# A change to a kernel

A Trainium2 kernel in raw Bass. Each change is traced through the code before it is run; then its result is given, and at the end why.

## The inputs

The reference program's inputs, by name, type and shape:

~~~text
x: float32 [8, 128, 256]
ctx_2048: float32 [8, 128, 256]
mask_SxS2_bc0: bool [128, 128]
mask_BxS2_bk0: bool [8, 128]
g_xattn: float32 [1]
g_ffn: float32 [1]
L0_xattn_Wq: float32 [256, 256]
L0_xattn_bq: float32 [256]
L0_xattn_Wk: float32 [64, 256]
L0_xattn_bk: float32 [64]
L0_xattn_Wv: float32 [64, 256]
L0_xattn_bv: float32 [64]
L0_xattn_Wo: float32 [256, 256]
L0_xattn_bo: float32 [256]
L0_ffn_router_w: float32 [256, 16]
L0_ffn_gate_w: float32 [16, 256, 96]
L0_ffn_up_w: float32 [16, 256, 96]
L0_ffn_down_w: float32 [16, 96, 256]
~~~

## The kernel

This version passes the check below. Parts that the changes do not touch are left out, as marked.

~~~python
import numpy as np
from contextlib import ExitStack
import concourse.bass as bass
from concourse import mybir
P = 128
NB = 8
L = 128
NT = NB * L
D = 256
DC = D // P
HD = 8
G = 8
R = 4
GH = G // 2
QR = GH * HD
NQ = 2
TH = NT // NQ
TPH = NB // NQ
E = 16
F = 96
EPS = 1e-5
BIG = float(2 ** 100)
SCALE = 1.0 / float(np.sqrt(np.float32(HD)))
VW = 32
KR = 3 * QR + 2 * G
KZ = 3
LEAD = 12
PRE = 9
CH = NB * G
FT = E * F // P
WR = 3
GUC = 2 * DC * P
C_ID, C_G, C_IOTA, C_EPS, C_MH, C_ONE, C_N = 0, 128, 144, 160, 168, 176, 180
F32 = mybir.dt.float32
F32R = mybir.dt.float32r
BF16 = mybir.dt.bfloat16
U8 = mybir.dt.uint8
U32 = mybir.dt.uint32
ALU = mybir.AluOpType
ACT = mybir.ActivationFunctionType
X = mybir.AxisListType.X
def shape_constants():
    c = np.zeros((P, C_N), np.float32)
    p = np.arange(P)[:, None]
    g = np.arange(G)[None, :]
    c[:, C_ID:C_ID + P] = np.eye(P)
    score = (p % QR // HD == g % GH) & (p < 3 * QR)
    maxima = ((p - 3 * QR) % G == g) & (p >= 3 * QR) & (p < KR)
    c[:, C_G:C_G + G] = score | maxima
    c[:, C_IOTA:C_IOTA + E] = np.arange(E)
    c[:, C_EPS:C_EPS + NB] = EPS
    c[:, C_MH:C_MH + NB] = -0.5
    c[:, C_ONE] = 1.0
    return c
def expert_rows():
    e = np.arange(2 * E)[:, None] % E
    return (np.arange(FT * P)[None, :] // F == e).astype(np.bool_)
def build(nc, x, ctx_in, m_qk, m_pad, g_x, g_f, Wq, bq, Wk, bk, Wv, bv, Wo, bo, Rw, Gw, Uw, Dw, consts, pick, out):
    es = ExitStack()
    with es:
        def sb(name, shape, dt=F32):
            return es.enter_context(nc.sbuf_tensor(name, shape, dt))
        def sem(name):
            return es.enter_context(nc.semaphore(name))
        cst = sb("cst", [P, C_N])
        ident = cst[:, C_ID:C_ID + P]
        ident_b = sb("ident_b", [P, P], BF16)
        x_sb = sb("x_sb", [P, NB, D])
# ... lines 69 to 74 left out
        NQW, NKW = DC * D, DC * P
# ... lines 76 to 83 left out
        NBC = 2 * R + 3
# ... lines 85 to 98 left out
        tg = sb("tg", [P, 2])
# ... lines 100 to 109 left out
        aT = [sb(f"aT{i}", [P, DC, L], F32R) for i in range(2)]
        s16 = vT
        sn = sb("sn", [P, NB, E])
        top = sb("top", [P, NB, 8])
        topi = sb("topi", [P, NB, 8], U32)
        topf = sb("topf", [P, NB, 8])
        dif = sb("dif", [P, NB])
        e2 = sb("e2", [P, NB])
        den2 = sb("den2", [P, NB])
        w1 = sb("w1", [P, NB])
        w2 = sb("w2", [P, NB])
        cb1 = sb("cb1", [P, NB, E])
        cb2 = sb("cb2", [P, NB, E])
        comb = sb("comb", [P, NB, E])
        p_flat = pT[:].rearrange("p h j n -> p (h j n)")
        q_flat = q4[:].rearrange("p h r n -> p (h r n)")
        act_g = p_flat[:, 0:2 * TH].rearrange("p (s n) -> p s n", s=2)
        h_su = p_flat[:, 2 * TH:4 * TH].rearrange("p (s n) -> p s n", s=2)
        h_all = p_flat[:, 4 * TH:5 * TH]
        hh = q_flat[:, 0:2 * TH].rearrange("p (s n) -> p s n", s=2)
        hl = q_flat[:, 2 * TH:4 * TH].rearrange("p (s n) -> p s n", s=2)
        c2 = sb("c2", [P, NB, 2, E], F32R)
        pick_n = sb("pick_n", [2 * E, FT * P], U8)
        pick_r = w_t[:, 0:FT * P]
        cwT = w_t[:, FT * P:FT * P + NT]
        zero = sb("zero", [P, 1])
        def gu_view(t, flat):
            return t[:].rearrange(flat)[:, 0:WR * GUC].rearrange("p (s m c f) -> p s m c f", s=WR, m=2, c=DC)
        raw_gu = gu_view(c_sb, "p b d -> p (b d)")
        w_gu = [gu_view(t, "p c n -> p (c n)") for t in cT]
        raw_d = padf[:, 0:WR * D].rearrange("p (s n) -> p s n", s=WR)
        w_d = [sb(f"w_d{i}", [P, WR, D], F32R) for i in range(2)]
        bank = [es.enter_context(nc.psum_tensor(f"bank{i}", [P, 512], F32)) for i in range(8)]
# ... lines 143 to 150 left out
        xb_ok = sem("xb_ok")
        kz_ok = sem("kz_ok")
        pick_ok = sem("pick_ok")
        var_ok = sem("var_ok")
        rstd_ok = sem("rstd_ok")
        xn_ok = sem("xn_ok")
        brow_ok = sem("brow_ok")
        d_k4 = [sem(f"d_k4_{h}") for h in range(NQ)]
        d_q4 = [[sem(f"d_q4_{h}_{r}") for r in range(R)] for h in range(NQ)]
        job_done = sem("job_done")
        job_hi = sem("job_hi")
        job_lo = sem("job_lo")
        v_ok = sem("v_ok")
        mt_ok = sem("mt_ok")
        s_done = sem("s_done")
        max_ok = sem("max_ok")
        m_parts = sem("m_parts")
        st_done = sem("st_done")
        p_done = sem("p_done")
        pv_done = sem("pv_done")
        o_ok = sem("o_ok")
        masks_f = sem("masks_f")
        rw_ok = sem("rw_ok")
        vec = sem("vec")
        tg_ok = sem("tg_ok")
        dif_ok, e2_ok, c2_ok = sem("dif_ok"), sem("e2_ok"), sem("c2_ok")
        w_ok = sem("w_ok")
        g_done = sem("g_done")
        u_done = sem("u_done")
        u_free = sem("u_free")
        a_ok = sem("a_ok")
        h_ok = sem("h_ok")
        y_done = sem("y_done")
        fin_ok = sem("fin_ok")
        PHASE_A = [("wkv",), ("c", 0, 0), ("c", 0, 1), ("wq",), ("x", 0, 0), ("x", 0, 1), ("bias",), ("kv", 0),
                   ("q", 0, 0), ("q", 0, 1), ("MT", 0)]
        AT_SLOT = {("vn", 0): 0, ("c", 1, 0): 1, ("c", 1, 1): 2, ("wo",): 3, ("x", 1, 0): 5, ("x", 1, 1): 6,
                   ("kv", 1): 8, ("q", 1, 0): 9, ("q", 1, 1): 11, ("vn", 1): 16}
        NORM_SLOT = {}
        for b in range(NB):
            if b:
                AT_SLOT["MT", b] = G * b - 3
            at = (7, 10, 12, 14, 18, 19) if b < NB - 1 else (7, 9, 11, 13, 15, 16)
            for j, k in zip((("TO", b, 0), ("TO", b, 1), ("AT", b), ("WO", b), None, ("YT", b)), at):
                if j:
                    AT_SLOT[j] = G * b + k
                else:
                    NORM_SLOT[b] = G * b + k
        ROUTE = {"SC": (48, 74), "SN": (49, 75), "best": (51, 76), "exp": (52, 77), "weights": (53, 77),
                 "experts": (54, 78), "CT": (56, 79)}
        for k in ("SC", "SN", "CT"):
            for h in range(NQ):
                AT_SLOT[k, h] = ROUTE[k][h]
        ORDER = [(t, h) for h in range(NQ) for t in range(WR)] + [(t, h) for t in range(WR, FT) for h in range(NQ)]
        LASTN = {t: max(n for n, (u, _) in enumerate(ORDER) if u == t) for t in range(FT)}
        UP_SLOT = {0: 64, 1: 66, 2: 70, 3: 75, 4: 77}
        CB_SLOT = {0: 66, 1: 69, 2: 73, 3: 80}
        DOWN_SLOT = {0: 68, 1: 71, 2: 76}
        SLOTS = 82
        for n, s in CB_SLOT.items():
            AT_SLOT["CB", n] = s
        LATER = sorted(AT_SLOT, key=lambda j: AT_SLOT[j])
        LATER += [("CB", n) for n in range(len(CB_SLOT), len(ORDER))]
        JOBS = PHASE_A + LATER
        NA = len(PHASE_A)
        jn = {j: n for n, j in enumerate(JOBS)}
        ALL = (0, 1, 2, 3)
        hn, count = {}, 0
        for j in JOBS:
            if j[0] in ("wkv", "wq", "wo", "c", "x", "kv", "q", "AT", "YT"):
                hn[j] = count
                count += 4 if j[0] == "q" else 1
        ln = {j: n for n, j in enumerate(j for j in JOBS if j[0] != "MT")}
        def emptied(j):
            return (mt_ok, j[1] + 1) if j[0] == "MT" else (job_lo, ln[j] + 1)
        BANK = {j: 2 + n % 6 if n < NA - 1 else 6 + n % 2 for n, j in enumerate(JOBS)}
        def jbank(j):
            return bank[BANK[j]]
        def before(j):
            same = [k for k in JOBS[:jn[j]] if BANK[k] == BANK[j]]
            return same[-1] if same else None
        def issued(s):
            return PRE if s < 0 else min(CH, PRE + 2 * (s + 1), LEAD + s + 1)
        def ahead(s):
            return range(issued(s - 1), issued(s))
        def jobs_at(s):
            return [j for j in LATER if AT_SLOT.get(j) == s]
        def takes_at(s):
            return ([(j, (2, 3)) for j in jobs_at(s - 2) if j[0] == "q"] +
                    [(j, (0, 1) if j[0] == "q" else ALL) for j in jobs_at(s - 1)])
        def toks(t):
            return slice(t * L, (t + 1) * L)
        def half(h):
            return slice(h * TH, (h + 1) * TH)
        def pieces(t):
            out_, at = [], P * t
            while at < P * (t + 1):
                e = at // F
                n = min((e + 1) * F, P * (t + 1)) - at
                out_.append((e, at - e * F, at - e * F + n, at - P * t))
                at += n
            return out_
        block = es.enter_context(nc.Block())
        @block.sync
        def _(sp):
# ... lines 256 to 258 left out
            for hf in range(2):
                sp.dma_start(bperm[hf * R:(hf + 1) * R, 0:QR].rearrange("r (g d) -> r g d", g=GH),
                             bq.rearrange("(h g r d) -> h r g d", h=2, g=GH, r=R)[hf]).then_inc(d_b, 16)
            sp.dma_start(bperm[2 * R:2 * R + 2, 0:QR], bk.rearrange("(h n) -> h n", h=2)).then_inc(d_b, 16)
            sp.dma_start(bperm[NBC - 1:NBC, :].rearrange("a (u n) -> a u n", u=2),
                         bv.rearrange("(a n) -> a n", a=1).unsqueeze(1).to_broadcast([1, 2, 64])).then_inc(d_b, 16)
            sp.dma_start(gate[:, 0:1], g_x.rearrange("(a n) -> a n", a=1).to_broadcast([P, 1])).then_inc(d_gate, 16)
            sp.dma_start(gate[:, 1:2], g_f.rearrange("(a n) -> a n", a=1).to_broadcast([P, 1])).then_inc(d_gate, 16)
            sp.dma_start(bo_b[:], bo.rearrange("(a n) -> a n", a=1).to_broadcast([P, D])).then_inc(d_bo, 16)
            sp.dma_start(pad_u[:], m_pad.rearrange("(a b) k -> a (b k)", a=1).to_broadcast([P, NB * L])).then_inc(d_mask, 16)
            sp.dma_start(mqk_u[:], m_qk).then_inc(d_mask, 16)
            def copy_keys(h):
                sp.wait_ge(job_hi, hn["kv", h] + 1)
                sp.dma_start(k4[QR:2 * QR, :, half(h)].bitcast(F32), k4[0:QR, :, half(h)].bitcast(F32)).then_inc(d_k4[h], 16)
            def copy_queries(h):
                for r in range(R):
                    sp.wait_ge(job_hi, hn["q", h, r // 2] + 2 * (r % 2 + 1))
                    sp.dma_start(q4[2 * QR:3 * QR, :, r, half(h)].bitcast(F32),
                                 q4[0:QR, :, r, half(h)].bitcast(F32)).then_inc(d_q4[h][r], 16)
# ... lines 278 to 281 left out
            sp.dma_start(wo_n[:], Wo.rearrange("(o p) d -> p o d", p=P)).then_inc(d_wo, 16)
            sp.dma_start(rw_n[:], Rw.rearrange("(c p) e -> p c e", p=P)).then_inc(d_rw, 16)
            sp.dma_start(pick_n[:], pick).then_inc(d_pick, 16)
            copy_keys(0)
            copy_queries(0)
            sp.wait_ge(job_done, jn["c", 1, 1] + 1)
            sp.wait_ge(mask_ok, 1)
            for t in range(FT):
                if t >= WR:
                    sp.wait_ge(w_ok, t - WR + 1)
                s = t % WR
                for m, W in enumerate((Gw, Uw)):
                    for e, f0, f1, at in pieces(t):
                        sp.dma_start(raw_gu[:, s, m, :, at:at + f1 - f0],
                                     W[e, :, f0:f1].rearrange("(c p) f -> p c f", p=P)).then_inc(d_raw[s], 16)
                sp.dma_start(raw_d[:, s], Dw.rearrange("e f d -> (e f) d")[t * P:(t + 1) * P]).then_inc(d_raw[s], 16)
                if t == WR - 1:
                    copy_keys(1)
                    copy_queries(1)
# ... lines 301 to 308 left out
        def _(pool):
            n_own = [0]
            def step(ins):
                n_own[0] += 1
                ins.then_inc(pool_step, 1)
                pool.wait_ge(pool_step, n_own[0])
            def inverse_deviation(k, t0, n):
                pool.wait_ge(var_ok, k + 1)
                step(pool.tensor_tensor(vare[:, t0:t0 + n], mv[:, t0:t0 + n, 1], cst[:, C_EPS:C_EPS + n], ALU.add))
                pool.tensor_tensor(rstd[:, t0:t0 + n], vare[:, t0:t0 + n], cst[:, C_MH:C_MH + n],
                                   ALU.pow).then_inc(rstd_ok, 1)
            pool.memset(k4[:].bitcast(F32), 1.0)
            pool.memset(zero[:], 0.0).then_inc(pool_init, 1)
            pool.memset(vz[:], 0.0).then_inc(pool_init, 1)
            pool.wait_ge(d_cst, 16)
# ... lines 324 to 328 left out
            def separate_keys(b):
                if b >= KZ:
                    pool.wait_ge(st_done, G * (b - KZ + 1))
                s = b % KZ
                for hf in range(2):
                    g = slice(GH * hf, GH * (hf + 1))
                    ins = pool.tensor_tensor(
                        kz[0:KR, s, g],
                        k4[0:KR, hf, toks(b)].bitcast(F32).unsqueeze(1).to_broadcast([KR, GH, L]),
                        cst[0:KR, C_G + GH * hf:C_G + GH * (hf + 1)].unsqueeze(2).to_broadcast([KR, GH, L]), ALU.mult)
                    ins.then_inc(kz_ok, 1)
            pool.wait_ge(masks_f, 2)
            pool.tensor_tensor(cmask[:], padf[:].rearrange("p (b k) -> p b k", b=NB),
                               mqk[:].unsqueeze(1).to_broadcast([P, NB, L]), ALU.add).then_inc(mask_ok, 1)
            pool.wait_ge(*emptied(("kv", 0)))
            pool.wait_ge(d_k4[0], 16)
            separate_keys(0)
# ... lines 346 to 349 left out
            pool.wait_ge(d_bo, 16)
            step(pool.tensor_tensor(bo_b[:], bo_b[:], tg[:, 0:1].to_broadcast([P, D]), ALU.mult))
            pool.wait_ge(d_x, 32)
            pool.tensor_tensor(xb_sb[:], x_sb[:], bo_b[:].unsqueeze(1).to_broadcast([P, NB, D]), ALU.add).then_inc(xb_ok, 1)
            def split_weights(t):
                s = t % WR
                pool.wait_ge(d_raw[s], raw_count[t])
                if t == 0:
                    pool.wait_ge(job_done, jn["kv", 1] + 1)
                if t >= WR:
                    pool.wait_ge(y_done, 2 * (LASTN[t - WR] + 1))
                gu = raw_gu[:, s]
                pool.tensor_tensor(w_gu[0][:, s], gu, zero[:].unsqueeze(2).unsqueeze(3).to_broadcast([P, 2, DC, P]), ALU.add)
                step(pool.tensor_tensor(w_d[0][:, s], raw_d[:, s], zero[:].to_broadcast([P, D]), ALU.add))
                pool.tensor_tensor(w_gu[1][:, s], gu, w_gu[0][:, s].bitcast(F32), ALU.subtract)
                pool.tensor_tensor(w_d[1][:, s], raw_d[:, s], w_d[0][:, s].bitcast(F32), ALU.subtract).then_inc(w_ok, 1)
            for b in range(NB):
                if b + KZ < NB:
                    if b + KZ == TPH:
                        pool.wait_ge(*emptied(("kv", 1)))
                        pool.wait_ge(d_k4[1], 16)
                    separate_keys(b + KZ)
                if b == 1:
                    pool.memset(rw[0][:].bitcast(F32), 0.0)
                    pool.memset(rw[1][:].bitcast(F32), 0.0).then_inc(pool_init, 1)
                    pool.wait_ge(job_done, jn["q", 1, 1] + 1)
                    step(pool.memset(w_t[:, 0:FT * P + NT].bitcast(F32), 0.0))
                    pool.wait_ge(d_pick, 16)
                    pool.tensor_copy(pick_r[0:2 * E], pick_n[:]).then_inc(pick_ok, 1)
                if b in (3, 4, 5):
                    split_weights(b - 3)
                inverse_deviation(NQ + b, b, 1)
            for t in range(WR, FT):
                split_weights(t)
        @block.scalar
        def _(sc):
            sc.dma_start(cst[:], consts).then_inc(d_cst, 16)
            sc.dma_start(wkv_n[0:64, :], Wk).then_inc(d_wkv, 16)
            sc.dma_start(wkv_n[64:128, :], Wv).then_inc(d_wkv, 16)
            def high(j, parts=ALL):
                sc.wait_ge(job_done, jn[j] + 1)
                ps, k = jbank(j), j[0]
                if k == "wkv":
# ... lines 393 to 401 left out
                elif k == "kv":
                    if j[1] == 0:
                        sc.wait_ge(pool_init, 1)
                    for hf in range(2):
                        ins = nc.scalar.activation(k4[0:QR, hf, half(j[1])], ps[QR * hf:QR * (hf + 1), :],
# ... lines 407 to 414 left out
                elif k == "MT":
                    rows = slice(3 * QR, KR)
                    src = ps[rows, :].rearrange("p (r q) -> p r q", r=R)
                    nc.scalar.copy(q4[rows, 0, :, toks(j[1])], src)
                    nc.scalar.copy(q4[rows, 1, :, toks(j[1])], src).then_inc(mt_ok, 1)
                    return
                elif k == "AT":
                    if j[1]:
                        sc.wait_ge(job_done, jn["WO", j[1] - 1] + 1)
                    ins = nc.scalar.copy(aT[0][:], ps[:, 0:D].rearrange("p (c q) -> p c q", c=DC))
                elif k == "YT":
                    ins = nc.scalar.copy(xT[0][:, :, toks(j[1])], ps[:, 0:D].rearrange("p (c q) -> p c q", c=DC))
                ins.then_inc(job_hi, 1)
            def take_values(h):
                nc.scalar.activation(vT[64:128, half(h)], jbank(("kv", h))[64:128, :], ACT.Identity,
                                     bias=bias[64:128, NBC - 1:NBC]).then_inc(v_ok, 1)
            for j in PHASE_A:
                if j == ("kv", 0):
                    sc.wait_ge(d_gate, 32)
                    nc.scalar.activation(tg[:], gate[:], ACT.Tanh).then_inc(tg_ok, 1)
                    sc.wait_ge(*emptied(("bias",)))
                if j in hn:
                    high(j)
            take_values(0)
            high(("MT", 0))
            def copy_o(b, hf):
                sc.wait_ge(pv_done, 2 * b + hf + 1)
                if b:
                    sc.wait_ge(job_done, jn["TO", b - 1, hf] + 1)
                nc.scalar.copy(o_sb[:, hf], bank[4 + hf][:]).then_inc(o_ok, 1)
            def silu(n):
                sc.wait_ge(g_done, n + 1)
                if n >= 2:
                    sc.wait_ge(u_free, n - 1)
                nc.scalar.activation(act_g[:, n % 2], bank[0][:], ACT.Silu).then_inc(a_ok, 1)
            for s in range(SLOTS):
                if s < CH:
                    b, i = s // G, s % G
                    sc.wait_ge(st_done, s + 1)
                    if b and i % 4 == 0:
                        sc.wait_ge(pv_done, 2 * (b - 1) + i // 4 + 1)
                    nc.scalar.activation(pT[:, i // 4, i % 4, :], bank[2 + s % 2][:], ACT.Exp,
                                         scale=SCALE).then_inc(p_done, 1)
                for j, parts in takes_at(s):
                    if j in hn or j[0] == "MT":
                        high(j, parts)
                    if j == ("kv", 1):
                        take_values(1)
                if s % G == 6 and s < CH:
                    copy_o(s // G, 0)
                if s % G == 1 and G < s < CH + G:
                    copy_o(s // G - 1, 1)
                for h in range(NQ):
                    if s == ROUTE["exp"][h]:
                        sc.wait_ge(dif_ok, h + 1)
                        t = slice(h * TPH, (h + 1) * TPH)
                        nc.scalar.activation(e2[:, t], dif[:, t], ACT.Exp).then_inc(e2_ok, 1)
                for n, at in UP_SLOT.items():
                    if s == at + 1:
                        silu(n)
            for n in range(len(UP_SLOT), len(ORDER)):
                silu(n)
        @block.vector
        def _(ve):
            n_own = [0]
            def own(ins):
                n_own[0] += 1
                return ins.then_inc(vec, 1)
            def settle():
                ve.wait_ge(vec, n_own[0])
            def statistics(t0, n):
                for t in range(t0, t0 + n):
                    own(nc.vector.bn_stats(stats[:, t], x_sb[:, t]))
                settle()
                for t in range(t0, t0 + n):
                    ins = nc.vector.bn_aggr(mv[:, t], stats[:, t])
                ins.then_inc(var_ok, 1)
            def normalise(k, t0, n):
                ve.wait_ge(rstd_ok, k + 1)
                for t in range(t0, t0 + n):
                    ins = nc.vector.tensor_scalar(xn[:, t], x_sb[:, t], mv[:, t, 0:1], rstd[:, t:t + 1],
                                                  ALU.subtract, ALU.mult)
                ins.then_inc(xn_ok, 1)
            def minus(dst, ps, hi):
                return nc.vector.tensor_tensor(dst, ps, hi.bitcast(F32), ALU.subtract)
            def minus_biased(dst, ps, col, hi):
                return nc.vector.scalar_tensor_tensor(dst, ps, col, hi.bitcast(F32), ALU.add, ALU.subtract)
            def take(j, parts=ALL):
# ... lines 503 to 526 left out
                    ve.wait_ge(pool_init, 3)
                    ins = nc.vector.tensor_copy(vz[:, j[1] * TPH:(j[1] + 1) * TPH, :, 0:HD],
                                                ps[:, 0:TPH * 64].rearrange("p (b g d) -> p b g d", b=TPH, g=G))
                elif k == "q":
                    for i in parts:
                        ve.wait_ge(job_hi, hn[j] + i + 1)
                        hf, r, src = i % 2, 2 * j[2] + i // 2, QR * i
                        ins = minus_biased(q4[QR:2 * QR, hf, r, half(j[1])], ps[src:src + QR, :],
                                           bias[0:QR, hf * R + r:hf * R + r + 1], q4[0:QR, hf, r, half(j[1])])
                    if parts[-1] != ALL[-1]:
                        return
                elif k == "TO":
                    _, b, hf = j
                    v = ps[:].rearrange("p (r j c) -> p r j c", r=R, c=VW)
                    if b:
                        ve.wait_ge(*emptied(("TO", b - 1, hf)))
                        ve.wait_ge(job_done, jn["AT", b - 1] + 1)
                    own(nc.vector.reciprocal(rden[:, hf], v[:, :, :, HD]))
                    settle()
                    a = an[:, 4 * hf:4 * hf + 4].rearrange("p j r d -> p r j d")
                    ins = nc.vector.tensor_tensor(a, v[:, :, :, 0:HD], rden[:, hf].unsqueeze(3).to_broadcast([P, R, 4, HD]),
                                                  ALU.mult)
                elif k == "AT":
                    ins = minus(aT[1][:], ps[:, 0:D].rearrange("p (c q) -> p c q", c=DC), aT[0][:])
# ... lines 551 to 563 left out
                elif k == "CT":
                    ins = nc.vector.tensor_copy(cwT[0:2 * E, half(j[1])], ps[0:2 * E, :])
                ins.then_inc(job_lo, 1)
                if k == "WO":
                    ve.wait_ge(*emptied(j))
                    statistics(j[1], 1)
            ve.wait_ge(d_x, 16)
# ... lines 571 to 582 left out
            nc.vector.tensor_copy(bperm[0:2 * R + 2, QR:P].rearrange("p (u n) -> p u n", n=QR),
                                  bperm[0:2 * R + 2, 0:QR].unsqueeze(1).to_broadcast([2 * R + 2, P // QR - 1, QR])).then_inc(brow_ok, 1)
            take(("x", 0, 0))
            take(("x", 0, 1))
            ve.wait_ge(d_mask, 32)
            nc.vector.tensor_scalar(mqk[:], mqk_u[:], -BIG, None, ALU.mult).then_inc(masks_f, 1)
            nc.vector.tensor_scalar(padf[:], pad_u[:], -BIG, None, ALU.mult).then_inc(masks_f, 1)
            take(("bias",))
            take(("kv", 0))
            take(("q", 0, 0))
            def row_max(n):
                r, hf = n % G // 2, n % 2
                ve.wait_ge(s_done, n + 1)
                if n >= G:
                    ve.wait_ge(m_parts, n // G)
                nc.vector.tensor_reduce(mneg[:, r, 4 * hf:4 * hf + 4], bank[n % 2][:].rearrange("p (g k) -> p g k", g=4),
                                        X, ALU.max, negate=True).then_inc(max_ok, 1)
            def max_parts(b):
                ve.wait_ge(max_ok, G * (b + 1))
                if b:
                    ve.wait_ge(job_done, jn["MT", b - 1] + 1)
                else:
                    ve.wait_ge(pool_init, 3)
                own(nc.vector.tensor_copy(mt[:, :, 3 * QR:3 * QR + G], mneg[:]))
                settle()
                nc.vector.tensor_tensor(mt[:, :, 3 * QR + G:KR], mneg[:], mt[:, :, 3 * QR:3 * QR + G].bitcast(F32), ALU.subtract).then_inc(m_parts, 1)
            def best_two(h):
                ve.wait_ge(*emptied(("SN", h)))
                tiles = range(h * TPH, (h + 1) * TPH)
                t4 = slice(h * TPH, (h + 1) * TPH)
                for t in tiles:
                    own(nc.vector.max(top[:, t], sn[:, t]))
                settle()
                nc.vector.tensor_tensor(dif[:, t4], top[:, t4, 1], top[:, t4, 0], ALU.subtract).then_inc(dif_ok, 1)
                for t in tiles:
                    own(nc.vector.max_index(topi[:, t], top[:, t], sn[:, t]))
                settle()
                own(nc.vector.tensor_copy(topf[:, t4, 0:2], topi[:, t4, 0:2]))
            def two_weights(h):
                t4 = slice(h * TPH, (h + 1) * TPH)
                ve.wait_ge(e2_ok, h + 1)
                own(nc.vector.tensor_scalar(den2[:, t4], e2[:, t4], 1.0, None, ALU.add))
                settle()
                own(nc.vector.reciprocal(w1[:, t4], den2[:, t4]))
                settle()
                own(nc.vector.tensor_scalar(w1[:, t4], w1[:, t4], tg[:, 1:2], None, ALU.mult))
                settle()
                own(nc.vector.tensor_tensor(w2[:, t4], w1[:, t4], e2[:, t4], ALU.mult))
                settle()
            def expert_weights(h):
                t4 = slice(h * TPH, (h + 1) * TPH)
                iota = cst[:, C_IOTA:C_IOTA + E]
                for t in range(h * TPH, (h + 1) * TPH):
                    own(nc.vector.tensor_scalar(cb1[:, t], iota, topf[:, t, 0:1], w1[:, t:t + 1], ALU.is_equal, ALU.mult))
                    own(nc.vector.tensor_scalar(cb2[:, t], iota, topf[:, t, 1:2], w2[:, t:t + 1], ALU.is_equal, ALU.mult))
                settle()
                own(nc.vector.tensor_tensor(comb[:, t4], cb1[:, t4], cb2[:, t4], ALU.add))
                settle()
                own(nc.vector.tensor_copy(c2[:, t4, 0], comb[:, t4]))
                settle()
                nc.vector.tensor_tensor(c2[:, t4, 1], comb[:, t4], c2[:, t4, 0].bitcast(F32), ALU.subtract).then_inc(c2_ok, 1)
            def gated(n):
                ve.wait_ge(a_ok, n + 1)
                ve.wait_ge(u_done, n + 1)
                if n == 0:
                    ve.wait_ge(pv_done, 2 * NB)
                if n >= 2:
                    ve.wait_ge(job_lo, ln["CB", n - 2] + 1)
                nc.vector.tensor_tensor(h_su[:, n % 2], act_g[:, n % 2], bank[1][:], ALU.mult).then_inc(u_free, 1)
            def weigh(n):
                j = ("CB", n)
                ve.wait_ge(u_free, n + 1)
                ve.wait_ge(job_done, jn[j] + 1)
                if n:
                    ve.wait_ge(h_ok, n)
                nc.vector.tensor_tensor(h_all, h_su[:, n % 2], jbank(j)[:], ALU.mult).then_inc(job_lo, 1)
                ve.wait_ge(*emptied(j))
                if n >= 2:
                    ve.wait_ge(y_done, 2 * (n - 1))
                own(nc.vector.tensor_copy(hh[:, n % 2], h_all))
                settle()
                nc.vector.tensor_tensor(hl[:, n % 2], h_all, hh[:, n % 2].bitcast(F32), ALU.subtract).then_inc(h_ok, 1)
            for n in range(GH):
                row_max(n)
            take(("q", 0, 1))
            for n in range(GH, G):
                row_max(n)
            max_parts(0)
            for n in range(G, PRE):
                row_max(n)
            ve.wait_ge(d_x, 32)
            for s in range(SLOTS):
                for n in ahead(s):
                    row_max(n)
                    if n % G == G - 1:
                        max_parts(n // G)
                if s == 0:
                    statistics(TPH, TPH)
                if s == 20:
                    ve.wait_ge(pool_init, 4)
                    ve.wait_ge(d_rw, 16)
                    own(nc.vector.tensor_copy(rw[0][:, :, 0:E], rw_n[:]))
                    settle()
                    nc.vector.tensor_tensor(rw[1][:, :, 0:E], rw_n[:], rw[0][:, :, 0:E].bitcast(F32), ALU.subtract).then_inc(rw_ok, 1)
                for j, parts in takes_at(s):
                    if j[0] == "CB":
                        weigh(j[1])
                    elif j[0] != "MT":
                        take(j, parts)
                if s == 3:
                    normalise(1, TPH, TPH)
                for b in range(NB):
                    if s == NORM_SLOT[b]:
                        normalise(NQ + b, b, 1)
                for n, at in UP_SLOT.items():
                    if s == at + 1:
                        gated(n)
                for h in range(NQ):
                    if s == ROUTE["best"][h]:
                        best_two(h)
                    if s == ROUTE["weights"][h]:
                        two_weights(h)
                    if s == ROUTE["experts"][h]:
                        expert_weights(h)
            for n in range(len(DOWN_SLOT), len(ORDER)):
                if n + 2 < len(ORDER):
                    gated(n + 2)
                if n + 1 < len(ORDER):
                    weigh(n + 1)
            for y in range(NB // 2):
                ve.wait_ge(y_done, 2 * (len(ORDER) - NQ + y // 2) + y % 2 + 1)
                for t in (2 * y, 2 * y + 1):
                    ins = nc.vector.tensor_tensor(x_sb[:, t], bank[2 + y][:, t % 2 * D:(t % 2 + 1) * D], x_sb[:, t], ALU.add)
                ins.then_inc(fin_ok, 1)
        @block.tensor
        def _(pe):
            def mm(dst, a, b, start, stop):
                return nc.tensor.matmul(dst, a, b, start=start, stop=stop, skip_group_check=True)
            def three(dst, st, mv_, chunks, first=True):
                terms = [(st[0], mv_[0]), (st[0], mv_[1]), (st[1], mv_[0])]
                last = None
                for c in range(chunks):
                    for k, (a, b) in enumerate(terms):
                        last = mm(dst, a(c), b(c), first and c == 0 and k == 0, c == chunks - 1 and k == 2)
                return last
            def job(j):
                if before(j) is not None:
                    pe.wait_ge(*emptied(before(j)))
                    if before(j)[0] == "kv":
                        pe.wait_ge(v_ok, before(j)[1] + 1)
# ... lines 733 to 741 left out
                elif k in ("wq", "wo"):
                    src = wq_n if k == "wq" else wo_n
                    pe.wait_ge(d_wq if k == "wq" else d_wo, 16)
                    for c in range(DC):
                        for o in range(DC):
# ... lines 747 to 762 left out
                elif k == "kv":
                    pe.wait_ge(*emptied(("c", j[1], 1)))
                    ins = three(ps[:], [lambda c, i=i: wkv[i][:, c] for i in range(2)],
                                [lambda c, i=i: cT[i][:, c, half(j[1])] for i in range(2)], DC)
                elif k == "q":
                    pe.wait_ge(*emptied(("x", j[1], 1)))
                    ins = three(ps[:], [lambda c, i=i: wq[i][:, c, j[2] * P:(j[2] + 1) * P] for i in range(2)],
                                [lambda c, i=i: xT[i][:, c, half(j[1])] for i in range(2)], DC)
# ... lines 771 to 778 left out
                elif k == "AT":
                    pe.wait_ge(*emptied(("TO", j[1], 1)))
                    a = an[:].rearrange("p g r d -> p (g r d)")
                    for c in range(DC):
                        ins = nc.tensor.transpose(ps[:, c * L:(c + 1) * L], a[:, c * P:(c + 1) * P], ident)
                elif k == "WO":
                    pe.wait_ge(*emptied(("AT", j[1])))
                    ins = three(ps[:, 0:D], [lambda c, i=i: aT[i][:, c] for i in range(2)],
                                [lambda c, i=i: wo[i][:, c] for i in range(2)], DC)
                elif k == "YT":
                    pe.wait_ge(xn_ok, NQ + j[1] + 1)
                    for c in range(DC):
                        ins = nc.tensor.transpose(ps[:, c * L:(c + 1) * L], xn[:, j[1], c * P:(c + 1) * P], ident)
                elif k == "SC":
                    pe.wait_ge(*emptied(("YT", (j[1] + 1) * TPH - 1)))
                    pe.wait_ge(rw_ok, 1)
                    ins = three(ps[:], [lambda c, i=i: rw[i][:, c] for i in range(2)],
                                [lambda c, i=i: xT[i][:, c, half(j[1])] for i in range(2)], DC)
                elif k == "SN":
                    pe.wait_ge(*emptied(("SC", j[1])))
                    for t in range(TPH):
                        ins = nc.tensor.transpose(ps[:, t * E:(t + 1) * E], s16[0:E, toks(j[1] * TPH + t)], ident[0:E, 0:E])
# ... lines 801 to 805 left out
                elif k == "CB":
                    t, h = ORDER[j[1]]
                    pe.wait_ge(*emptied(("CT", h)))
                    pe.wait_ge(pick_ok, 1)
                    ins = mm(ps[:], pick_r[:, t * P:(t + 1) * P], cwT[:, half(h)], True, True)
                ins.then_inc(job_done, 1)
            for j in PHASE_A[:NA - 1]:
                job(j)
            def scores_q(n):
                b, r, hf = n // G, n % G // 2, n % 2
                if n >= 2:
                    pe.wait_ge(max_ok, n - 1)
                if n % G == 0:
                    pe.wait_ge(kz_ok, 2 * (b + 1))
                if b % TPH == 0 and hf == 0:
                    pe.wait_ge(*emptied(("q", b // TPH, r // 2)))
                    pe.wait_ge(d_q4[b // TPH][r], 16)
                s, g4, ps = b % KZ, slice(4 * hf, 4 * hf + 4), bank[n % 2]
                mm(ps[:], q4[0:3 * QR, hf, r, toks(b)], kz[0:3 * QR, s, g4].rearrange("p g k -> p (g k)"), True, False)
                mm(ps[:], ident_b[:], cmask[:, b].unsqueeze(1).to_broadcast([P, 4, L]), False, True).then_inc(s_done, 1)
            def scores_k(n):
                b, g = n // G, n % G
                if n >= 2:
                    pe.wait_ge(p_done, n - 1)
                if g == 0:
                    pe.wait_ge(*emptied(("MT", b)))
                s, ps = b % KZ, bank[2 + n % 2][:].rearrange("p (r q) -> p r q", r=R)
                mm(ps, cmask[:, b], ident_b[:].unsqueeze(1).to_broadcast([P, R, L]), True, False)
                mm(ps, kz[0:KR, s, g], q4[0:KR, g // GH, :, toks(b)], False, True).then_inc(st_done, 1)
            def weigh_values(b, hf):
                pe.wait_ge(p_done, G * b + 4 * hf + 4)
                if b:
                    pe.wait_ge(o_ok, 2 * (b - 1) + hf + 1)
                for j in range(4):
                    ins = mm(bank[4 + hf][VW * j:VW * (j + 1), :], vz[:, b, 4 * hf + j], pT[:, hf, j], True, True)
                ins.then_inc(pv_done, 1)
            def up(n):
                t, h = ORDER[n]
                s = t % WR
                pe.wait_ge(w_ok, t + 1)
                pe.wait_ge(*emptied(("YT", (h + 1) * TPH - 1)))
                if n == 0:
                    pe.wait_ge(max_ok, CH)
                for m, done, free in ((0, g_done, a_ok), (1, u_done, u_free)):
                    if n:
                        pe.wait_ge(free, n)
                    three(bank[m][:], [lambda c, i=i: w_gu[i][:, s, m, c] for i in range(2)],
                          [lambda c, i=i: xT[i][:, c, half(h)] for i in range(2)], DC).then_inc(done, 1)
            def down(n):
                t, h = ORDER[n]
                s = t % WR
                pe.wait_ge(h_ok, n + 1)
                if n == 0:
                    pe.wait_ge(p_done, CH)
                    pe.wait_ge(o_ok, 2 * NB)
                for u in range(TPH):
                    ins = three(bank[2 + (h * TPH + u) // 2][:, u % 2 * D:(u % 2 + 1) * D],
                                [lambda c, i=i: (hh, hl)[i][:, n % 2, toks(u)] for i in range(2)],
                                [lambda c, i=i: w_d[i][:, s] for i in range(2)], 1, first=(t == 0 and u % 2 == 0))
                    if u % 2:
                        ins.then_inc(y_done, 1)
# ... lines 867 to 894 left out
_INS = ['x', 'ctx_2048', 'mask_SxS2_bc0', 'mask_BxS2_bk0', 'g_xattn', 'g_ffn', 'L0_xattn_Wq', 'L0_xattn_bq',
        'L0_xattn_Wk', 'L0_xattn_bk', 'L0_xattn_Wv', 'L0_xattn_bv', 'L0_xattn_Wo', 'L0_xattn_bo',
        'L0_ffn_router_w', 'L0_ffn_gate_w', 'L0_ffn_up_w', 'L0_ffn_down_w']
def kernel(**inputs):
# ... lines 899 to 902 left out
    for name in _INS:
        a = np.ascontiguousarray(inputs[name])
        arrays[f"in_{name}"] = a
        args.append(nc.dram_tensor(f"in_{name}", a.shape, mybir.dt.from_np(a.dtype), kind="ExternalInput").ap())
    c = shape_constants()
    arrays["shape_constants"] = c
    args.append(nc.dram_tensor("shape_constants", c.shape, F32, kind="ExternalInput").ap())
    c = expert_rows()
    arrays["expert_rows"] = c
    args.append(nc.dram_tensor("expert_rows", c.shape, U8, kind="ExternalInput").ap())
    args.append(nc.dram_tensor("out_0", (NB, L, D), F32, kind="ExternalOutput").ap())
# ... lines 914 to 917 left out
~~~

## The check

Each version is built for the chip and then run in the instruction-level simulator with its race detector on. The run must end, and the outputs must be finite and agree with the reference within bounds. A version can fail by a data race, a semaphore race, a deadlock, NaN or inf, wrong values, a read of memory that it has not written, or a refusal by the build. The simulator fills memory that was never written with NaN and refuses most reads of bytes that still belong to an earlier tile.

## Change 1, to the kernel above

~~~diff
--- before.py
+++ after.py
@@ -30,7 +30,7 @@
 FT = E * F // P
 WR = 3
 GUC = 2 * DC * P
-C_ID, C_G, C_IOTA, C_EPS, C_MH, C_ONE, C_N = 0, 128, 144, 160, 168, 176, 180
+C_ID, C_G, C_IOTA, C_EPS, C_MH, C_E, C_N = 0, 128, 144, 160, 168, 176, 180
 F32 = mybir.dt.float32
 F32R = mybir.dt.float32r
 BF16 = mybir.dt.bfloat16
@@ -50,7 +50,7 @@
     c[:, C_IOTA:C_IOTA + E] = np.arange(E)
     c[:, C_EPS:C_EPS + NB] = EPS
     c[:, C_MH:C_MH + NB] = -0.5
-    c[:, C_ONE] = 1.0
+    c[:, C_E:C_E + TPH] = np.e
     return c
 def expert_rows():
     e = np.arange(2 * E)[:, None] % E
@@ -116,6 +116,7 @@
         dif = sb("dif", [P, NB])
         e2 = sb("e2", [P, NB])
         den2 = sb("den2", [P, NB])
+        inv2 = sb("inv2", [P, NB])
         w1 = sb("w1", [P, NB])
         w2 = sb("w2", [P, NB])
         cb1 = sb("cb1", [P, NB, E])
@@ -160,6 +161,7 @@
         job_done = sem("job_done")
         job_hi = sem("job_hi")
         job_lo = sem("job_lo")
+        q_lo = sem("q_lo")
         v_ok = sem("v_ok")
         mt_ok = sem("mt_ok")
         s_done = sem("s_done")
@@ -175,6 +177,7 @@
         tg_ok = sem("tg_ok")
         dif_ok, e2_ok, c2_ok = sem("dif_ok"), sem("e2_ok"), sem("c2_ok")
         w_ok = sem("w_ok")
+        wd_ok = sem("wd_ok")
         g_done = sem("g_done")
         u_done = sem("u_done")
         u_free = sem("u_free")
@@ -196,8 +199,7 @@
                     AT_SLOT[j] = G * b + k
                 else:
                     NORM_SLOT[b] = G * b + k
-        ROUTE = {"SC": (48, 74), "SN": (49, 75), "best": (51, 76), "exp": (52, 77), "weights": (53, 77),
-                 "experts": (54, 78), "CT": (56, 79)}
+        ROUTE = {"SC": (48, 74), "SN": (49, 75), "best": (51, 76), "weights": (53, 77), "CT": (55, 78)}
         for k in ("SC", "SN", "CT"):
             for h in range(NQ):
                 AT_SLOT[k, h] = ROUTE[k][h]
@@ -220,9 +222,13 @@
             if j[0] in ("wkv", "wq", "wo", "c", "x", "kv", "q", "AT", "YT"):
                 hn[j] = count
                 count += 4 if j[0] == "q" else 1
-        ln = {j: n for n, j in enumerate(j for j in JOBS if j[0] != "MT")}
+        ln = {j: n for n, j in enumerate(j for j in JOBS if j[0] not in ("MT", "q"))}
         def emptied(j):
-            return (mt_ok, j[1] + 1) if j[0] == "MT" else (job_lo, ln[j] + 1)
+            if j[0] == "MT":
+                return mt_ok, j[1] + 1
+            if j[0] == "q":
+                return q_lo, R * j[1] + 2 * (j[2] + 1)
+            return job_lo, ln[j] + 1
         BANK = {j: 2 + n % 6 if n < NA - 1 else 6 + n % 2 for n, j in enumerate(JOBS)}
         def jbank(j):
             return bank[BANK[j]]
@@ -288,7 +294,7 @@
             sp.wait_ge(mask_ok, 1)
             for t in range(FT):
                 if t >= WR:
-                    sp.wait_ge(w_ok, t - WR + 1)
+                    sp.wait_ge(wd_ok, t - WR + 1)
                 s = t % WR
                 for m, W in enumerate((Gw, Uw)):
                     for e, f0, f1, at in pieces(t):
@@ -356,13 +362,15 @@
                 pool.wait_ge(d_raw[s], raw_count[t])
                 if t == 0:
                     pool.wait_ge(job_done, jn["kv", 1] + 1)
+                gu = raw_gu[:, s]
+                if t >= WR:
+                    pool.wait_ge(u_done, LASTN[t - WR] + 1)
+                step(pool.tensor_tensor(w_gu[0][:, s], gu, zero[:].unsqueeze(2).unsqueeze(3).to_broadcast([P, 2, DC, P]), ALU.add))
+                pool.tensor_tensor(w_gu[1][:, s], gu, w_gu[0][:, s].bitcast(F32), ALU.subtract).then_inc(w_ok, 1)
                 if t >= WR:
                     pool.wait_ge(y_done, 2 * (LASTN[t - WR] + 1))
-                gu = raw_gu[:, s]
-                pool.tensor_tensor(w_gu[0][:, s], gu, zero[:].unsqueeze(2).unsqueeze(3).to_broadcast([P, 2, DC, P]), ALU.add)
                 step(pool.tensor_tensor(w_d[0][:, s], raw_d[:, s], zero[:].to_broadcast([P, D]), ALU.add))
-                pool.tensor_tensor(w_gu[1][:, s], gu, w_gu[0][:, s].bitcast(F32), ALU.subtract)
-                pool.tensor_tensor(w_d[1][:, s], raw_d[:, s], w_d[0][:, s].bitcast(F32), ALU.subtract).then_inc(w_ok, 1)
+                pool.tensor_tensor(w_d[1][:, s], raw_d[:, s], w_d[0][:, s].bitcast(F32), ALU.subtract).then_inc(wd_ok, 1)
             for b in range(NB):
                 if b + KZ < NB:
                     if b + KZ == TPH:
@@ -379,6 +387,11 @@
                 if b in (3, 4, 5):
                     split_weights(b - 3)
                 inverse_deviation(NQ + b, b, 1)
+                if b in (TPH, NB - 1):
+                    h = b // (NB - 1)
+                    t4 = slice(h * TPH, (h + 1) * TPH)
+                    pool.wait_ge(dif_ok, h + 1)
+                    pool.tensor_tensor(e2[:, t4], cst[:, C_E:C_E + TPH], dif[:, t4], ALU.pow).then_inc(e2_ok, 1)
             for t in range(WR, FT):
                 split_weights(t)
         @block.scalar
@@ -464,11 +477,6 @@
                     copy_o(s // G, 0)
                 if s % G == 1 and G < s < CH + G:
                     copy_o(s // G - 1, 1)
-                for h in range(NQ):
-                    if s == ROUTE["exp"][h]:
-                        sc.wait_ge(dif_ok, h + 1)
-                        t = slice(h * TPH, (h + 1) * TPH)
-                        nc.scalar.activation(e2[:, t], dif[:, t], ACT.Exp).then_inc(e2_ok, 1)
                 for n, at in UP_SLOT.items():
                     if s == at + 1:
                         silu(n)
@@ -533,8 +541,9 @@
                         hf, r, src = i % 2, 2 * j[2] + i // 2, QR * i
                         ins = minus_biased(q4[QR:2 * QR, hf, r, half(j[1])], ps[src:src + QR, :],
                                            bias[0:QR, hf * R + r:hf * R + r + 1], q4[0:QR, hf, r, half(j[1])])
-                    if parts[-1] != ALL[-1]:
-                        return
+                        if hf:
+                            ins.then_inc(q_lo, 1)
+                    return
                 elif k == "TO":
                     _, b, hf = j
                     v = ps[:].rearrange("p (r j c) -> p r j c", r=R, c=VW)
@@ -618,27 +627,27 @@
                     own(nc.vector.max_index(topi[:, t], top[:, t], sn[:, t]))
                 settle()
                 own(nc.vector.tensor_copy(topf[:, t4, 0:2], topi[:, t4, 0:2]))
-            def two_weights(h):
+                settle()
+                iota = cst[:, C_IOTA:C_IOTA + E].unsqueeze(1).to_broadcast([P, TPH, E])
+                for i, cb in enumerate((cb1, cb2)):
+                    own(nc.vector.tensor_tensor(cb[:, t4], iota, topf[:, t4, i].unsqueeze(2).to_broadcast([P, TPH, E]),
+                                                ALU.is_equal))
+            def expert_weights(h):
                 t4 = slice(h * TPH, (h + 1) * TPH)
                 ve.wait_ge(e2_ok, h + 1)
                 own(nc.vector.tensor_scalar(den2[:, t4], e2[:, t4], 1.0, None, ALU.add))
                 settle()
-                own(nc.vector.reciprocal(w1[:, t4], den2[:, t4]))
-                settle()
-                own(nc.vector.tensor_scalar(w1[:, t4], w1[:, t4], tg[:, 1:2], None, ALU.mult))
-                settle()
-                own(nc.vector.tensor_tensor(w2[:, t4], w1[:, t4], e2[:, t4], ALU.mult))
-                settle()
-            def expert_weights(h):
-                t4 = slice(h * TPH, (h + 1) * TPH)
-                iota = cst[:, C_IOTA:C_IOTA + E]
-                for t in range(h * TPH, (h + 1) * TPH):
-                    own(nc.vector.tensor_scalar(cb1[:, t], iota, topf[:, t, 0:1], w1[:, t:t + 1], ALU.is_equal, ALU.mult))
-                    own(nc.vector.tensor_scalar(cb2[:, t], iota, topf[:, t, 1:2], w2[:, t:t + 1], ALU.is_equal, ALU.mult))
+                own(nc.vector.reciprocal(inv2[:, t4], den2[:, t4]))
+                settle()
+                own(nc.vector.tensor_scalar(w1[:, t4], inv2[:, t4], tg[:, 1:2], None, ALU.mult))
+                own(nc.vector.scalar_tensor_tensor(w2[:, t4], inv2[:, t4], tg[:, 1:2], e2[:, t4], ALU.mult, ALU.mult))
+                settle()
+                for cb, w in ((cb1, w1), (cb2, w2)):
+                    own(nc.vector.tensor_tensor(cb[:, t4], cb[:, t4], w[:, t4].unsqueeze(2).to_broadcast([P, TPH, E]),
+                                                ALU.mult))
                 settle()
                 own(nc.vector.tensor_tensor(comb[:, t4], cb1[:, t4], cb2[:, t4], ALU.add))
-                settle()
-                own(nc.vector.tensor_copy(c2[:, t4, 0], comb[:, t4]))
+                own(nc.vector.tensor_tensor(c2[:, t4, 0], cb1[:, t4], cb2[:, t4], ALU.add))
                 settle()
                 nc.vector.tensor_tensor(c2[:, t4, 1], comb[:, t4], c2[:, t4, 0].bitcast(F32), ALU.subtract).then_inc(c2_ok, 1)
             def gated(n):
@@ -662,11 +671,11 @@
                 own(nc.vector.tensor_copy(hh[:, n % 2], h_all))
                 settle()
                 nc.vector.tensor_tensor(hl[:, n % 2], h_all, hh[:, n % 2].bitcast(F32), ALU.subtract).then_inc(h_ok, 1)
-            for n in range(GH):
+            take(("q", 0, 1), (0, 1))
+            for n in range(G):
                 row_max(n)
-            take(("q", 0, 1))
-            for n in range(GH, G):
-                row_max(n)
+                if n == 1:
+                    take(("q", 0, 1), (2, 3))
             max_parts(0)
             for n in range(G, PRE):
                 row_max(n)
@@ -694,16 +703,14 @@
                 for b in range(NB):
                     if s == NORM_SLOT[b]:
                         normalise(NQ + b, b, 1)
-                for n, at in UP_SLOT.items():
-                    if s == at + 1:
-                        gated(n)
                 for h in range(NQ):
                     if s == ROUTE["best"][h]:
                         best_two(h)
                     if s == ROUTE["weights"][h]:
-                        two_weights(h)
-                    if s == ROUTE["experts"][h]:
                         expert_weights(h)
+                for n, at in UP_SLOT.items():
+                    if s == at + 1:
+                        gated(n)
             for n in range(len(DOWN_SLOT), len(ORDER)):
                 if n + 2 < len(ORDER):
                     gated(n + 2)
@@ -815,10 +822,10 @@
                 b, r, hf = n // G, n % G // 2, n % 2
                 if n >= 2:
                     pe.wait_ge(max_ok, n - 1)
-                if n % G == 0:
-                    pe.wait_ge(kz_ok, 2 * (b + 1))
+                if n % G < 2:
+                    pe.wait_ge(kz_ok, 2 * b + hf + 1)
                 if b % TPH == 0 and hf == 0:
-                    pe.wait_ge(*emptied(("q", b // TPH, r // 2)))
+                    pe.wait_ge(q_lo, R * (b // TPH) + r + 1)
                     pe.wait_ge(d_q4[b // TPH][r], 16)
                 s, g4, ps = b % KZ, slice(4 * hf, 4 * hf + 4), bank[n % 2]
                 mm(ps[:], q4[0:3 * QR, hf, r, toks(b)], kz[0:3 * QR, s, g4].rearrange("p g k -> p (g k)"), True, False)
@@ -854,6 +861,7 @@
             def down(n):
                 t, h = ORDER[n]
                 s = t % WR
+                pe.wait_ge(wd_ok, t + 1)
                 pe.wait_ge(h_ok, n + 1)
                 if n == 0:
                     pe.wait_ge(p_done, CH)
~~~

### Trace

1. The hunks in order.
- Constants: `C_ONE` becomes `C_E` at column 176, four columns of `np.e`; `C_N` stays 180.
- New SBUF tensor `inv2` [P, NB]; new semaphores `q_lo`, `wd_ok`.
- `ROUTE` loses "exp" and "experts"; CT moves from (56, 79) to (55, 78).
- `ln` drops "q" jobs; `emptied` of a q is `q_lo >= R*h + 2*(half+1)`.
- SP waits `wd_ok` in place of `w_ok` before refilling raw slots.
- `split_weights`: gate/up split first, gated on `u_done`, posts `w_ok`; the down split follows on `y_done`, posts `wd_ok`.
- Pool computes `e2` by pow at b = 4 and 7; ScalarE's Exp goes.
- `take` of q posts `q_lo` per odd i, returns without `job_lo`.
- Routing weights on VectorE rewritten; PHASE_A tail and slot loop reordered.
- PE: `kz_ok` per half, `q_lo` per r, `wd_ok` in `down`.

2. Constants. Columns 176..179 fit C_N = 180. Was `C_ONE` used elsewhere? No printed line uses it besides its definition; omitted lines cannot be read. `cst` arrives by the DMA on `d_cst`, and Pool waits `d_cst, 16` early. `inv2` adds 32 bytes per partition.

3. `q_lo` counts. Each q job has parts i = 0..3, r = 2*j[2] + i//2, hf = i%2, so an increment lands at i = 1 and i = 3. Job (0,0) gives 1, 2; (0,1) gives 3, 4; (1,0) gives 5, 6; (1,1) gives 7, 8. `emptied(("q",0,0))` = 0+2 = 2; ("q",0,1) = 4; ("q",1,0) = 6; ("q",1,1) = 8. These agree. `scores_q` waits R*(b//4)+r+1: r = 0 needs 1, r = 3 needs 4; b = 4, r = 0 needs 5. They agree.
Does an increment at i = 1 cover i = 0? VectorE's queue is strict FIFO, and the increment fires when i = 1 completes. The two writes are hf 0 then hf 1 of the same r; the first score of r reads hf 0. The previous code had the same cover over four instructions with one increment, but that is not itself a reason. The Trainium skill states ScalarE/VectorE/GpSimdE queues are strict FIFO, and the instruction drain means the next does not start until the pipe empties; so i = 1 completing follows i = 0 completing. Closed by that order.

4. `ln` after removing q. `job_lo` posted by `take` once per non-MT, non-q job, plus `weigh` for CB. Is VectorE order equal to JOBS order? Phase A: take calls are wkv, c, c, wq, x, x, bias, kv in order, q apart. LATER is sorted by slot and `takes_at(s)` lists slot s-1 jobs, plus the q halves from s-2. q is off `job_lo` entirely, so the late half no longer disturbs counts. `weigh` of CB jobs: CB 0..3 at slots 66, 69, 73, 80. CT 0 at 55 comes before them; CT 1 at 78 comes before CB 3 at 80. The counts keep JOBS order since both derive from `AT_SLOT`.
Does CT's new slot collide? Slot 55 with b = 6: G*b+k for k in (7,10,12,14,18,19) gives 55, 58... at b = 6, and b = 5 gives 47, 50, 52, 54, 58, 59. So TO(6,0) sits at 55 as well. Two jobs in one slot: sorted is stable by `AT_SLOT` insertion, so TO(6,0), inserted first, precedes CT 0 in LATER; `jobs_at` iterates LATER, and so do PE and VectorE, provided PE's slot loop (omitted) uses `jobs_at`. Slot 78: b = 7 uses 63, 65, 67, 69, 71(norm), 72; none at 78. CB 1 already shares 69 with WO 7, so sharing is normal.

5. Does the CT placement deadlock? CT 0's PE lines are omitted, though `c2_ok` must be its wait. `expert_weights(0)` runs on VectorE at s = 53; `best_two(0)` at s = 51. PE at 55 waits for VectorE slot 53's work. VectorE at 53 first needs `row_max` of ahead(53): issued(53) = min(64, 9+108, 12+54 = 66) = 64, and issued(52) = min(64, 65) = 64, so empty; all row maxima were issued by s = 51. Takes at 53 are slot-52 jobs (AT 5), which PE issues at 52 before 55. Nothing of VectorE at 53 needs PE past 55.

6. The `e2` move. Pool at b = 4: `inverse_deviation(NQ+4, 4, 1)` waits `var_ok`, posted by `statistics(4,1)` in take WO 4 (slot 32+14 = 46, taken at 47). Then it waits `dif_ok` 1 from `best_two(0)` at s = 51. `best_two(0)` needs SN 0, needs YT 3 (slot 24+19 = 43), needing rstd of block 3: Pool b = 3, already done. Before s = 51 does VectorE need anything from Pool beyond b = 4? `normalise(NQ+4)` at NORM_SLOT[4] = 32+18 = 50 needs `rstd_ok` 7, issued before the wait. `kz` for b = 7 was issued at Pool b = 4 before `inverse_deviation`: b+KZ = 7. `separate_keys(7)` needs st_done 8*5 = 40, i.e. scores_k slot 39. Good: all keys done. Next, b = 5: split_weights(2), then rstd for 5, needed at NORM 58. Fine.
At b = 7: `inverse_deviation(9,7,1)`, with var from WO 7 at slot 69, taken at 70; NORM_SLOT[7] = 56+15 = 71; then `dif_ok` 2 from s = 76. Then Pool idles until s = 76, and `split_weights(3)` follows. Who needs tile 3? ORDER: n = 0..2 are h = 0 t = 0..2, n = 3..5 are h = 1, n = 6 is t = 3. UP_SLOT covers n = 0..4 in slots. `best_two(1)` depends on ups through none past 4: `gated` at s = 76 for n = 3 (at 75) now comes after `best_two(1)`. UP 4 at 77 needs t = 1. No cycle.

7. pow semantics: `pow(in0 = e, in1 = dif)` is e^dif; the sister use raises `vare` to -0.5 with in0 the base. dif <= 0, so results lie in (0,1]. Pool operands are SBUF. fp32 e has about 1e-8 relative error; fine. `e2_ok` incremented once per half; VectorE waits h+1. Reuse of `e2`: halves are disjoint. Shapes [P,4] for `cst` and `dif`.

8. VectorE routing. `best_two` settles after topf; cb1/cb2 equality masks write [P,4,16] from iota broadcast and `topf[:, t4, i]`, [P,4], unsqueezed. In `expert_weights`, den2, settle (vec covers cb as well), inv2, settle, w1 and w2 both read inv2 and write distinct buffers, settle. `scalar_tensor_tensor` (inv2*tg)*e2 is legal: SBUF, one column scalar. In-place cb multiply follows the settle. comb and c2[...,0] both read cb1, cb2; c2 residual after settle: comb - c2hi. c2hi rounds the fp32 sum to F32R, equal to the copy. `tg` readiness: previously read there too, but the wait that orders VectorE after the Tanh would be in omitted lines; Pool's tg read is likewise omitted. The read moves by no slot. `vec` waits: `own` increments all on one engine; matches n_own.
WAR: h = 1 buffers are disjoint from h = 0.

9. Phase A tail on VectorE. take(q 0 1, (0,1)), row_max 0, 1, take (2,3), then rows 2..7. row_max(0) needs score 0, which needs q_lo 1 and d_q4[0][0]. copy_queries(0) r uses `job_hi` of ScalarE only. Does PE get past its PHASE_A[:NA-1] jobs? q(0,1) is the last, its bank wait is on an earlier job. MT 0 waits for `m_parts` presumably. Scores r = 2 (n = 4) wait q_lo 3, posted at (2,3) after row 1. row 1 needs score 1 which needs q_lo 1 and kz half 1. No cycle: kz from kv 0 and d_k4. Bank 0/1 scores versus phase A banks 2..7: disjoint. Row 1 while q(0,1) bank not emptied: bank index n = 9 → 2+3 = 5, reused by later users waiting through `before`/`emptied`; `weigh_values` uses bank 4/5 later with p_done after all scores, which requires max_parts(0), after the take.

10. `kz_ok` halves: separate_keys posts twice per b; wait 2b+1 at hf 0, 2b+2 at hf 1. Is scores_q's first-half read of kz half 0 only? g4 = slice(0,4). Yes. Pool increments in order: each increment comes from a Pool instruction; could half 1's increment precede half 0's? The eight Q7 cores run independently, but a core finishes N before N+1, so all-core completion stays ordered. scores_k for g reads kz head g after MT b, after m_parts, after every score of b. Rows KR include max indicators; fine. Kz slot reuse waits st_done of b-3, unchanged.

11. `split_weights`. t >= 3: w_gu slot overwritten after `u_done` LASTN+1: for t-3 = 0, LASTN = 3, u_done >= 4. `up(3)` posts g_done then u_done, PE in order; so all w_gu[s] reads are finished. w_d overwritten after y_done as before: y_done posts 2 per down (u = 1, 3), 2*(LASTN+1). The reference to hi in w_gu[1] follows `step`, which waits. `w_ok` at w_gu[1] completion; both gu written. `wd_ok` after w_d[1]; w_d[0] by step. SP refill on wd_ok t-2: raw_gu read by w_gu[1] earlier on Pool; per-core order makes completion of the last instruction cover it. raw_d read too. Raw hazards close.
First writes: w_gu views over cT; t = 0 waits job_done kv 1, kept before the gu write.

12. Deadlock in the tail: split(3)'s gu needs u_done 4, its d part y_done 8, i.e. down(3); split(4)'s gu is queued behind. up(6) needs w_ok 4, needing u_done 4. down(3) precedes or follows up(6)? Either way down(3) needs wd_ok 2 and h_ok 4. Then up(8), t = 4, needs w_ok 5 after split 3's d (down 3) and u_done 5. With lookahead of about two to three this is looser than before, when all needed y_done. `down` waits wd_ok t+1; down(6) needs 4: from down(3). Good.

13. gated moved after routing. At s = 78, `takes_at` includes nothing needing gated(4). At s = 76: best_two(1) waits SN 1 taken at 76, then gated(3), waiting a_ok 4. At s = 77: expert... "weights" is 77: waits e2_ok 2 from Pool, whose only wait is dif_ok 2 from s = 76, and var 10. No cycle. CB 2 at 73 weigh at 74 needs u_free 3: gated(2) at s = 71. Weigh 3 at 81 needs gated(3) at 76. CB 2's h = 0, CB 3 is h = 1: needs CT 1 at 78, taken 79. Good. gated(4) at s = 78 needs CB 2 lo at 74. Fine.

14. Bank parity: LATER order may change: CT 0 at 55 moves ahead of TO(6,1)... 58 and MT 7 at 53; YT(4) at 51. WO 5 is 54. Formerly at 56; nothing sits at 56 besides. Relative order with slot-55 TO(6,0) unchanged. CT 1 from 79 to 78: same order. So banks 6/7 are unchanged.

15. Weighed: the riskiest new access is the early overwrite of `w_gu` under `u_done`, closed by `pool.wait_ge(u_done, LASTN[t - WR] + 1)` and PE order; second is Pool's wait on `dif_ok`, closed by step 6. Residual risk lies in omitted users of `C_ONE` and the unseen part of PE's loop. The forecast is a pass.

Verdict before the run: it passes the check (chance of passing: 81 in 100).

### Result

The version passed the check.

## Why change 1 passed

A near version deadlocked:

~~~text
DeadlockException: Deadlock detected!
simulate(): machine quiescent with 25 timeline(s) still parked — deadlock:
  core 0 I-1269: parked on SemWait { wait: SyncWait { sync_type: semaphore, id: 154, ant_name: Some("e2_ok"), wait_mode: sem_ge_imm, wait_value: Some(1), wait_reg: None }, receive_overhead_ns: 7 }
  core 0 I-127: parked on SemWait { wait: SyncWait { sync_type: semaphore, id: 157, ant_name: Some("wd_ok"), wait_mode: sem_ge_imm, wait_value: Some(4), wait_reg: None }, receive_overhead_ns: 0 }
[cut]
~~~

From that version to this one:

~~~diff
--- before.py
+++ after.py
@@ -388,5 +388,5 @@
                     split_weights(b - 3)
                 inverse_deviation(NQ + b, b, 1)
-                if b in (5, NB - 1):
+                if b in (TPH, NB - 1):
                     h = b // (NB - 1)
                     t4 = slice(h * TPH, (h + 1) * TPH)
~~~

The likeliest break is where Pool's in-order program computes `e2`. VectorE at s = 53 (`ROUTE["weights"]`) waits `e2_ok` 1, and everything Pool issues earlier must be satisfiable without that step.

With `if b in (TPH, NB - 1):` the first pow follows `inverse_deviation(NQ + b, b, 1)` at b = 4. That needs `var_ok` 7, posted by `statistics` in the take of WO 4: slot 46, taken at s = 47. `dif_ok` 1 comes at s = 51. Both precede s = 53.

The near version has `if b in (5, NB - 1):`. h is still 0, but Pool must first pass the b = 5 deviation, which needs `var_ok` 8. WO 5 is at slot 54, taken at s = 55, behind VectorE's own `e2_ok` wait at 53. VectorE waits for Pool and Pool for VectorE.

The message shows VectorE's half: I-1269 is parked on `e2_ok` 1, which only VectorE waits for in the printed code. I-127 on `wd_ok` 4 is likely SP at t = 6: Pool has split tiles 0 to 2 only, so the count stays 3. The cut list does not name Pool's wait. The deciding rule comes from the code: each engine's waits block its later program.

On a chip. No chip run of this version is shown, and a pass in the simulator leaves that open.

The trace in hindsight. The forecast was right. Step 6 decided it: at b = 4 Pool's `var_ok` comes from slot 46, taken at 47, and `dif_ok` from s = 51, so no cycle.

False words:
- Step 3, "the next does not start until the pipe empties": the Vector engine page says an op that is not held starts earlier. By its model, i = 1 and i = 3 are held, their PSUM start quadrants being 1 and 3 after 0 and 2.
- Step 7, "about 1e-8": about 3e-8.
- Step 8, "Pool's tg read is likewise omitted": it is printed, with `bo_b`; the wait is not.
- Step 9, "posted at (2,3) after row 1": parts (0, 1) of q(0,1) have r = 2, so `q_lo` 3 is posted before row 0; parts (2, 3) post `q_lo` 4, for r = 3 (n = 6).
- Step 9, "reused by later users waiting through `before`/`emptied`": from MT 0 on, `BANK` gives only 6 and 7, so no later job uses bank 5; `weigh_values` and `down` do.
- Step 12, "down(3) needs wd_ok 2": `ORDER[3]` is (0, 1), so t = 0 and the wait is for `wd_ok` 1.
- Step 14, "moves ahead of": 55 follows MT 7 at 53, and 56 already preceded 58.

Steps 2, 4, 5, 8 and 9 lean on left-out lines. The pass settles the `C_ONE` doubt for the build.

To carry over. When a computation moves to another in-order engine, list every wait that engine meets before it and check that none depends on work its consumer issues after waiting for the result. Here one loop trip later closed the cycle.
